# A change to a kernel

A Trainium2 kernel in Tile for eight cores. Each change is traced through the code before it is run; then its result is given, and at the end why.

## The inputs

From the reference program:

~~~python
kernel_name = 'mk_flamingo_gated_d1_seqx_r4_076500'
~~~

The reference program's inputs, by name, type and shape, before any split over the cores:

~~~text
x: bfloat16 [4, 512, 1024]
ctx_4096: bfloat16 [4, 64, 1024]
g_xattn: bfloat16 [1]
g_ffn: bfloat16 [1]
L0_xattn_Wq: bfloat16 [1024, 1024]
L0_xattn_bq: bfloat16 [1024]
L0_xattn_Wk: bfloat16 [1024, 1024]
L0_xattn_bk: bfloat16 [1024]
L0_ffn_weight: bfloat16 [1024, 1024]
L0_ffn_bias: bfloat16 [1024]
L0_ffn_gate_w: bfloat16 [8, 1024]
L0_ffn_in_channel_scale: bfloat16 [8, 1024]
L0_ffn_out_channel_scale: bfloat16 [8, 1024]
~~~

## The kernel

This version passes the check below.

~~~python
import math
from concourse import bass, mybir
from concourse.libnrt import (
    PhysicalAddress,
    get_dma_mask_from_physical,
    logical_to_physical_core_id,
)
from concourse.masks import make_identity
BF = mybir.dt.bfloat16
F32 = mybir.dt.float32
ACTF = mybir.ActivationFunctionType
ALU = mybir.AluOpType
AX = mybir.AxisListType
POOL, SP = mybir.EngineType.Pool, mybir.EngineType.SP
ENGINES = {POOL, SP, mybir.EngineType.PE, mybir.EngineType.DVE, mybir.EngineType.Activation}
D = 1024
NC8 = D // 128
EPS = 1e-5
def input_shard_spec():
    return {
        "x": ("core_a", ("core_b", "hbm"), None),
        "ctx_4096": ("core_a", None, None),
        "L0_xattn_Wq": (("core_b", "hbm"), None),
        "L0_xattn_Wk": (("core_b", "hbm"), None),
        "L0_xattn_bq": (("core_b", "hbm"),),
        "L0_xattn_bk": (("core_b", "hbm"),),
    }
def _rank(arm, r):
    base = arm.logical - arm.logical % 8
    return PhysicalAddress.from_phys(logical_to_physical_core_id(base + r, 0))
def kernel(tc, ins, outs):
    nc = tc.nc
    with tc.sbuf_pool(name="sb", bufs=1) as P, tc.psum_pool(name="ps", bufs=1) as PS:
        with tc.manual_schedule(engines=ENGINES):
            _body(tc, nc, P, PS, ins, outs[0])
def _body(tc, nc, P, PS, ins, out):
    x, ctx = ins["x"], ins["ctx_4096"]
    wq, wk = ins["L0_xattn_Wq"], ins["L0_xattn_Wk"]
    bq, bk = ins["L0_xattn_bq"], ins["L0_xattn_bk"]
    w = ins["L0_ffn_weight"]
    V, S, T, G = nc.vector, nc.scalar, nc.tensor, nc.gpsimd
    J = range(2)
    def sb(name, shape, dt=BF):
        return P.tile(shape, dt, name=name)
    def ps(tag, shape, dt, bufs):
        return PS.tile(shape, dt, name=tag, tag=tag, bufs=bufs)
    def big():
        return ps("b", [128, 512], F32, 5)
    def trp(tag="b", bufs=5):
        return ps(tag, [128, 1024], BF, bufs)
    def after(inst, dep, why):
        tc.add_manual_dep(inst.ins, dep.ins.name,
                          mybir.DependencyInfo(mybir.DependencyClass.Sync, mybir.DependencyReason.DATA), reason=why)
    ctxn = sb("ctxn", [128, D])
    nc.sync.dma_start(out=ctxn[:], in_=ctx[:, :, :].rearrange("b p d -> (b p) d"))
    wkn = sb("wkn", [128, 2, D])
    for dc in J:
        nc.sync.dma_start(out=wkn[:, dc, :], in_=wk[dc * 128:(dc + 1) * 128, :])
    xn = [sb(f"xn{j}", [128, D]) for j in J]
    wqs = sb("wqs", [128, 2, D])
    bkc = sb("bkc", [128, 2])
    bqc = sb("bqc", [128, 2])
    gg = sb("gg", [128, 2])
    gate = sb("gate", [8, D])
    mhalf = sb("mhalf", [128, 2], F32)
    V.memset(mhalf[:], -0.5)
    scr = sb("scr", [128, 2], F32)
    S.activation(scr[:], mhalf[:], ACTF.Exp)
    S.dma_start(out=gate[:], in_=ins["L0_ffn_gate_w"][:, :])
    S.dma_start(out=gg[:, 0:1], in_=ins["g_xattn"][:].unsqueeze(0).to_broadcast([128, 1]))
    S.dma_start(out=gg[:, 1:2], in_=ins["g_ffn"][:].unsqueeze(0).to_broadcast([128, 1]))
    with nc.allow_non_contiguous_dma(reason="256 bias elements"):
        S.dma_start(out=bkc[:], in_=bk[:].rearrange("(c p) -> p c", p=128))
        S.dma_start(out=bqc[:], in_=bq[:].rearrange("(c p) -> p c", p=128))
    ident = sb("ident", [128, 128])
    make_identity(nc, ident[:])
    warm = sb("warm", [128, 512])
    V.memset(warm[:], 0.0)
    onec = sb("onec", [128, 128])
    V.memset(onec[:], 1.0)
    io = sb("io", [128, 2, D])
    V.memset(io[:], 0.0)
    ctxb = sb("ctxb", [128, 2, D])
    V.memset(ctxb[:], 0.0)
    BROW = (64, 0)
    at = [sb(f"at{j}", [128, 128]) for j in J]
    e2 = [sb(f"e2{j}", [128, 128]) for j in J]
    r2m = [sb(f"r2m{j}", [128, 72]) for j in J]
    aT = [sb(f"aT{j}", [128, 128]) for j in J]
    for t in at + e2 + aT:
        V.memset(t[:], 0.0)
    def filler(n):
        wp = big()
        for _ in range(n):
            i = T.matmul(wp[:], warm[:, 0:128], warm[:], start=True, stop=True)
        return i
    wl = filler(5)
    d = nc.sync.dma_start(out=wqs[:], in_=wq[:, :].rearrange("(c p) d -> p c d", p=128))
    after(d, wl, "the entry barrier goes first")
    nc.sync.dma_start(out=xn[0][:], in_=x[0])
    wn = [sb(f"wn{i}", [128, D]) for i in J]
    wno = sb("wno", [128, D])
    wnh = sb("wnh", [128, 512])
    for arm in tc.SwitchCoreId([SP], n=128):
        g = arm.logical % 4
        nc.sync.dma_start(out=wno[:], in_=w[(4 + g) * 128:(5 + g) * 128, :])
        nc.sync.dma_start(out=wnh[:], in_=w[(2 + g % 2) * 128:(3 + g % 2) * 128, g // 2 * 512:g // 2 * 512 + 512])
    nc.sync.dma_start(out=xn[1][:], in_=x[1])
    nc.sync.dma_start(out=io[0:8, 0, :], in_=ins["L0_ffn_in_channel_scale"][:, :])
    nc.sync.dma_start(out=io[0:8, 1, :], in_=ins["L0_ffn_out_channel_scale"][:, :])
    part = [sb(f"part{j}", [128, 4, 144]) for j in J]
    rs = [sb(f"rs{j}", [128, 4, 144]) for j in J]
    msum = [sb(f"msum{j}", [128, 144]) for j in J]
    mf = [sb(f"mf{j}", [128, 4, 144]) for j in J]
    PIECES = [(j, lo, lo + 256) for j in J for lo in range(0, D, 256)]
    every = [sb(f"every{i}", [128, 8, hi - lo]) for i, (j, lo, hi) in enumerate(PIECES)]
    sA = sb("sA", [128, 2, NC8, 128])
    sH = sb("sH", [128, 4, 4, 128])
    sB = sb("sB", [128, 4, NC8, 128])
    shared = [t[:] for t in rs + mf + every] + [sB[:], sH[:]]
    with tc.collective(replica_groups=[list(range(8))], shared_outs=shared, sems=6 + 2 * len(PIECES)) as cc:
        def transposed(src, *tag):
            tp = trp(*tag)
            for c in range(NC8):
                T.transpose(tp[:, c * 128:(c + 1) * 128], src[:, c * 128:(c + 1) * 128], ident[:])
            return tp[:].rearrange("p (c k) -> p c k", k=128)
        def transposed2(dst, src):
            for h in J:
                evac(dst, halfway(src, h), h)
        def halfway(src, h):
            tp = trp()
            for k in range(4):
                c = h * 4 + k
                T.transpose(tp[:, k * 128:(k + 1) * 128], src[:, c * 128:(c + 1) * 128], ident[:])
            return tp[:, 0:512].rearrange("p (c k) -> p c k", k=128)
        def evac(dst, tpv, h):
            if h == 0:
                S.activation(dst[:, 0:4, :], tpv, ACTF.Copy)
            else:
                V.tensor_copy(dst[:, 4:8, :], tpv)
        PT = sb("PT", [128, NC8, 144])
        transposed2(PT[:, :, 8:136], ctxn)
        wkT = [sb(f"wkT{dc}", [128, NC8, 128]) for dc in J]
        for dc in J:
            transposed2(wkT[dc], wkn[:, dc, :])
        bkf = sb("bkf", [128, 2], F32)
        G.tensor_copy(bkf[:], bkc[:])
        bqb = sb("bqb", [128, 2, 128])
        G.tensor_copy(bqb[:], bqc[:].unsqueeze(2).to_broadcast([128, 2, 128]))
        tg = sb("tg", [128, 2], F32)
        S.activation(tg[:], gg[:], ACTF.Tanh)
        kT = sb("kT", [128, 2, 128])
        kfirst = None
        for dc in J:
            kps = big()
            for c in range(NC8):
                i = T.matmul(kps[:, 0:128], wkT[dc][:, c, :], PT[:, c, 8:136], start=c == 0, stop=c == NC8 - 1)
                kfirst = kfirst or i
            V.tensor_scalar(kT[:, dc, :], kps[:, 0:128], bkf[:, dc:dc + 1], None, ALU.add)
        cmp_ = big()
        for c in range(NC8):
            T.matmul(cmp_[:, 0:1], PT[:, c, 8:136], onec[:, 0:1], start=c == 0, stop=c == NC8 - 1)
        gtp = trp()
        for c in range(NC8):
            T.transpose(gtp[:, c * 8:(c + 1) * 8], gate[:, c * 128:(c + 1) * 128], ident[0:8, 0:8])
        gv = gtp[:, 0:64].rearrange("p (c e) -> p c e", e=8)
        V.tensor_copy(PT[:, :, 0:8], gv)
        V.tensor_copy(PT[:, :, 136:144], gv)
        ncm = sb("ncm", [128, 1], F32)
        V.tensor_scalar(ncm[:], cmp_[:, 0:1], -1.0 / D, None, ALU.mult)
        ctxc = sb("ctxc", [128, D])
        parts = []
        for j in J:
            for h in J:
                mps = big()
                for k in range(4):
                    c = h * 4 + k
                    for dc in range(2):
                        T.matmul(mps[:, k * 64:(k + 1) * 64], wqs[:, dc, c * 128:(c + 1) * 128],
                                 kT[:, dc, j * 64:(j + 1) * 64], start=dc == 0, stop=dc == 1)
                o = part[j][:, 2 * h:2 * h + 2, 0:128]
                mv_ = mps[:, 0:256].rearrange("p (q c) -> p q c", q=2)
                if h == 1 and j == 0:
                    V.tensor_copy(o, mv_)
                else:
                    S.activation(o, mv_, ACTF.Copy)
            cps = big()
            for dc in range(2):
                T.matmul(cps[:, 0:64], bqb[:, dc, :], kT[:, dc, j * 64:(j + 1) * 64], start=dc == 0, stop=dc == 1)
            parts.append(S.activation(part[j][:, :, 128:144], cps[:, 0:64].rearrange("p (q c) -> p q c", q=4),
                                      ACTF.Copy, scale=1.0 / 32.0))
        for i in J:
            d = nc.sync.dma_start(out=wn[i][:], in_=w[i * 128:(i + 1) * 128, :])
            after(d, parts[0], "weights travel behind the exchange")
        def loads(dep):
            for j in J:
                d = nc.sync.dma_start(out=ctxb[j * 64:j * 64 + 64, j, :], in_=ctx[j])
                after(d, dep, "these travel behind the exchange")
                nc.sync.dma_start(out=ctxb[BROW[j]:BROW[j] + 1, j, :], in_=ins["L0_ffn_bias"][:].unsqueeze(0))
        for arm in tc.SwitchCoreId([POOL], n=128):
            me = arm.logical % 8
            for j in J:
                cc.remote_dma_fused([bass.RemoteDMATransfer(
                    dma_engine_mask=0xF << (4 * q), srcs=[part[j][:, q, :]],
                    dsts=[bass.Dst(rs[j][:, me % 4, :], rid=_rank(arm, me - me % 4 + q).rid,
                                   pnc=_rank(arm, me - me % 4 + q).pnc, write_sem=cc.sems[j].sem)])
                    for q in range(4)])
        for j in J:
            cc.wait_inc(cc.sems[j], 16, acquire=[rs[j][:]])
        def rsum(j):
            rp = big()
            for k in range(4):
                T.matmul(rp[:, 0:144], ident[:], rs[j][:, k, :], start=k == 0, stop=k == 3)
            mcopy = S.activation(msum[j][:], rp[:, 0:144], ACTF.Copy)
            if j == 0:
                loads(mcopy)
        def gather4(*moves):
            for arm in tc.SwitchCoreId([POOL], n=128):
                me = arm.logical % 8
                for src, dst, sem in moves:
                    cc.remote_dma_fused([bass.RemoteDMATransfer(
                        dma_engine_mask=0xFFFF, srcs=[src[:]],
                        dsts=[bass.Dst(dst[:, me % 4], rid=_rank(arm, me ^ dx).rid, pnc=_rank(arm, me ^ dx).pnc,
                                       write_sem=sem.sem) for dx in range(4)])])
            for src, dst, sem in moves:
                cc.wait_inc(sem, 64, acquire=[dst[:]])
        xcT = [sb(f"xcT{j}", [128, NC8, 128]) for j in J]
        vv = sb("vv", [128, 2], F32)
        v1e = sb("v1e", [128, 2], F32)
        r1 = sb("r1", [128, 2], F32)
        st = [sb(f"st{j}", [128, 2, 6], F32) for j in J]
        mv = [sb(f"mv{j}", [128, 2], F32) for j in J]
        xc = [sb(f"xc{j}", [128, D]) for j in J]
        def bn(j, h):
            V.bn_stats(st[j][:, h, :], xn[j][:, h * 512:(h + 1) * 512])
        def aggr(j):
            V.bn_aggr(mv[j][:], st[j][:])
        def center(j):
            V.tensor_scalar(xc[j][:], xn[j][:], mv[j][:, 0:1], None, ALU.subtract)
        def vstat(j):
            V.tensor_scalar(vv[:, j:j + 1], mv[j][:, 1:2], EPS, 1024.0, ALU.add, ALU.mult)
            G.tensor_tensor(r1[:, j:j + 1], vv[:, j:j + 1], mhalf[:, 0:1], ALU.pow)
        def veps(j):
            V.tensor_scalar(v1e[:, j:j + 1], mv[j][:, 1:2], EPS, None, ALU.add)
        us = [None, None]
        def uxc(j):
            us[j] = ps("u", [128, 512], F32, 1)
            for c in range(NC8):
                T.matmul(us[j][:, 0:72], xcT[j][:, c, :], PT[:, c, j * 72:j * 72 + 72], start=c == 0, stop=False)
        CE = [(slice(8, 72), slice(0, 8)), (slice(0, 64), slice(64, 72))]
        rowb = sb("rowb", [128, 144], F32)
        def gates():
            for j in J:
                G.tensor_copy(at[j][:, BROW[j]:BROW[j] + 1], tg[:, 1:2])
        def rowsums():
            sums = big()
            for c in range(NC8):
                T.matmul(sums[:, 0:144], onec[:], PT[:, c, :], start=c == 0, stop=c == NC8 - 1)
            return sums
        def grams():
            gram = big()
            for c in range(NC8):
                T.matmul(gram[:, 0:144], PT[:, c, 8:136], PT[:, c, :], start=c == 0, stop=c == NC8 - 1)
            return gram
        def gram1(j):
            gw = slice(j * 72, j * 72 + 72)
            V.scalar_tensor_tensor(r2m[j][:], rowb[:, gw], ncm[:], gram[:, gw], ALU.mult, ALU.add)
        def gram2(j):
            V.tensor_scalar(r2m[j][:, CE[j][0]], r2m[j][:, CE[j][0]], 0.5, None, ALU.mult)
        tps = {}
        def signT(i):
            tps[i] = transposed(wn[i], "sg", 2)
        def sign(i):
            S.activation(sA[:, i], tps[i], ACTF.Sign)
        sown = sb("sown", [128, NC8, 128])
        shalf = sb("shalf", [128, 4, 128])
        def signown():
            S.activation(sown[:], transposed(wno, "sg", 2), ACTF.Sign)
        def halfT():
            tps["h"] = tp = trp("sg", 2)
            for c in range(4):
                T.transpose(tp[:, c * 128:(c + 1) * 128], wnh[:, c * 128:(c + 1) * 128], ident[:])
        def signhalf():
            S.activation(shalf[:], tps["h"][:, 0:512].rearrange("p (c k) -> p c k", k=128), ACTF.Sign)
        eps, s, nm, e1, es, v2, ls, eT, q, r2, cf, yT, zT, xb, os, aps, aTb = ([None, None] for _ in range(17))
        def scores(j):
            s[j] = big()
            for c in range(NC8):
                T.matmul(s[j][:, 0:64], xcT[j][:, c, :], mf[j][:, c // 2, (c % 2) * 64:(c % 2) * 64 + 64],
                         start=c == 0, stop=c == NC8 - 1)
        def soft1(j):
            sp_ = s[j]
            s[j] = sb(f"s{j}", [128, 64], F32)
            V.scalar_tensor_tensor(s[j][:].rearrange("p (q c) -> p q c", q=4),
                                   sp_[:, 0:64].rearrange("p (q c) -> p q c", q=4), r1[:, j:j + 1],
                                   mf[j][:, :, 128:144], ALU.mult, ALU.add)
        def soft2(j):
            smax(j)
            sexp(j)
        def smax(j):
            nm[j] = sb(f"nm{j}", [128, 1], F32)
            V.tensor_reduce(nm[j][:], s[j][:], AX.X, ALU.max, negate=True)
        def sexp(j):
            e1[j] = sb(f"e1{j}", [128, 64], F32)
            es[j] = sb(f"es{j}", [128, 1], F32)
            S.activation(e1[j][:], s[j][:], ACTF.Exp, bias=nm[j][:], accum_out=es[j][:])
        def soft3(j):
            V.reciprocal(es[j][:], es[j][:])
        def soft4(j):
            V.tensor_scalar(at[j][:, j * 64:j * 64 + 64], e1[j][:], es[j][:], tg[:, 0:1], ALU.mult, ALU.mult)
        def attend(j):
            tp = trp()
            T.transpose(tp[:, 0:128], at[j][:], ident[:])
            aps[j] = tp
        def attend2(j):
            o, i = aT[j][j * 64:j * 64 + 64, :], aps[j][j * 64:j * 64 + 64, 0:128]
            if j == 0:
                V.tensor_copy(o, i)
            else:
                S.activation(o, i, ACTF.Copy)
        def attend3(j):
            aTb[j] = sb(f"aTb{j}", [128, 128])
            S.activation(aTb[j][:], aps[j][:, 0:128], ACTF.Copy)
        def router1(j):
            router1a(j)
            router1b(j)
        def router1a(j):
            T.matmul(us[j][:, 0:72], aT[j][:], r2m[j][:], start=False, stop=True)
        def router1b(j):
            u = us[j]
            dj = sb(f"dj{j}", [128, 64], F32)
            v2[j] = sb(f"v2{j}", [128, 1], F32)
            V.scalar_tensor_tensor(dj[:], u[:, CE[j][0]], 2.0 / D, at[j][:, j * 64:j * 64 + 64], ALU.mult, ALU.mult,
                                   accum_out=v2[j][:])
            nl = sb(f"nl{j}", [128, 1], F32)
            V.tensor_reduce(nl[:], u[:, CE[j][1]], AX.X, ALU.max, negate=True)
            V.tensor_scalar(v2[j][:], v2[j][:], v1e[:, j:j + 1], EPS, ALU.add, ALU.max)
            r2[j] = sb(f"r2{j}", [128, 1], F32)
            G.tensor_tensor(r2[j][:], v2[j][:], mhalf[:, 0:1], ALU.pow)
            ls[j] = sb(f"ls{j}", [128, 8], F32)
            V.tensor_scalar(ls[j][:], u[:, CE[j][1]], nl[:], None, ALU.add)
        def router2(j):
            q[j] = sb(f"q{j}", [128, 1], F32)
            S.activation(e2[j][:, 0:8], ls[j][:], ACTF.Exp, scale=r2[j][:], accum_out=q[j][:])
        def route(j):
            tp = trp()
            T.transpose(tp[:, 0:128], e2[j][:], ident[:])
            eps[j] = tp
        def route2(j):
            tp = eps[j]
            eT[j] = sb(f"eT{j}", [128, 128])
            V.tensor_copy(eT[j][:], tp[:, 0:128])
        def coef(j):
            coef1(j)
            coef2(j)
            coef3(j)
        def coef1(j):
            V.reciprocal(q[j][:], q[j][:])
        def coef2(j):
            V.tensor_tensor(q[j][:], q[j][:], q[j][:], ALU.mult)
        def coef3(j):
            cf[j] = sb(f"cf{j}", [128, 1], F32)
            V.tensor_scalar(cf[j][:], q[j][:], r2[j][:], tg[:, 1:2], ALU.mult, ALU.mult)
        yps, ips = {}, {}
        def ypart(j, hf):
            yT[j] = yT[j] or sb(f"yT{j}", [128, NC8, 128])
            h4 = slice(hf * 4, (hf + 1) * 4)
            yp = big()
            yps[j, hf] = yp
            whole = j == 0
            if whole:
                T.matmul(yp[:], ident[:], xcT[j][:, h4, :].rearrange("p c t -> p (c t)"), start=True, stop=False)
            for k in range(4):
                c = hf * 4 + k
                T.matmul(yp[:, k * 128:(k + 1) * 128], ctxc[:, c * 128:(c + 1) * 128], aT[j][:],
                         start=not whole, stop=k == 3 or not whole)
        def yevac(j, hf):
            src = yps[j, hf][:].rearrange("p (c t) -> p c t", t=128)
            dst = yT[j][:, hf * 4:(hf + 1) * 4, :]
            S.activation(dst, src, ACTF.Copy)
        def yadd(j, hf):
            dst = yT[j][:, hf * 4:(hf + 1) * 4, :]
            V.tensor_tensor(dst, dst, xcT[j][:, hf * 4:(hf + 1) * 4, :], ALU.add)
        xps, ops = {}, {}
        def resid(j, hf):
            resid1(j, hf)
            resid2(j, hf)
        def resid1(j, hf):
            xb[j] = xb[j] or sb(f"xb{j}", [128, D])
            cl = slice(hf * 512, (hf + 1) * 512)
            xps[j, hf] = xp = big()
            if j == 0:
                T.matmul(xp[:], ident[:], xn[j][:, cl], start=True, stop=False)
        def resid2(j, hf):
            cl = slice(hf * 512, (hf + 1) * 512)
            xp = xps[j, hf]
            T.matmul(xp[:], aTb[j][:], ctxb[:, j, cl], start=j == 1, stop=True)
        def rescopy(j, hf):
            cl = slice(hf * 512, (hf + 1) * 512)
            xp = xps[j, hf]
            if j == 0:
                S.activation(xb[j][:, cl], xp[:], ACTF.Copy)
            else:
                V.tensor_tensor(xb[j][:, cl], xp[:], xn[j][:, cl], ALU.add)
        def scaled(j, hf):
            zT[j] = zT[j] or sb(f"zT{j}", [128, NC8, 128])
            ip = big()
            for k in range(4):
                c = hf * 4 + k
                T.matmul(ip[:, k * 128:(k + 1) * 128], io[:, 0, c * 128:(c + 1) * 128], eT[j][:], start=True, stop=True)
            ips[j, hf] = ip
        def zevac(j, hf):
            ip = ips[j, hf]
            V.tensor_tensor(zT[j][:, hf * 4:(hf + 1) * 4, :], ip[:].rearrange("p (c t) -> p c t", t=128),
                            yT[j][:, hf * 4:(hf + 1) * 4, :], ALU.mult)
        def oscale(j, hf):
            os[j] = os[j] or sb(f"os{j}", [128, D])
            cl = slice(hf * 512, (hf + 1) * 512)
            op = big()
            T.matmul(op[:], eT[j][:], io[:, 1, cl], start=True, stop=True)
            ops[j, hf] = op
        def oscopy(j, hf):
            cl = slice(hf * 512, (hf + 1) * 512)
            op = ops[j, hf]
            S.activation(os[j][:, cl], op[:], ACTF.Copy)
        fins, fps, tms = {}, {}, {}
        def ffn(i):
            j, lo, hi = PIECES[i]
            n = hi - lo
            fp = big()
            fps[i] = fp
            for c in range(NC8):
                if lo < 256:
                    sx = sA[:, lo // 128:hi // 128, c, :]
                elif lo < 512:
                    sx = sH[:, c // 4 * 2:c // 4 * 2 + 2, c % 4, :]
                else:
                    sx = sB[:, lo // 128 - 4:hi // 128 - 4, c, :]
                T.matmul(fp[:, 0:n], zT[j][:, c, :], sx, start=c == 0, stop=c == NC8 - 1)
        def fout(i):
            j, lo, hi = PIECES[i]
            n = hi - lo
            fp = fps[i]
            tm = sb(f"tm{i}", [128, n])
            V.scalar_tensor_tensor(tm[:], fp[:, 0:n], cf[j][:], os[j][:, lo:hi], ALU.mult, ALU.mult)
            tms[i] = tm
        def fadd(i):
            j, lo, hi = PIECES[i]
            n = hi - lo
            tm = tms[i]
            fin = sb(f"fin{i}", [128, n])
            V.tensor_tensor(fin[:], tm[:], xb[j][:, lo:hi], ALU.add)
            fins[i] = fin
        def sends(pieces):
            for arm in tc.SwitchCoreId([POOL], n=128):
                me = arm.logical % 8
                root = _rank(arm, 0)
                mask = [get_dma_mask_from_physical(_rank(arm, r).phys, root.phys) for r in range(8)]
                for i in pieces:
                    near, far = cc.sems[6 + 2 * i:8 + 2 * i]
                    if me:
                        cc.remote_dma(every[i][:, me, :], fins[i][:], remote_sem=far if me > 3 else near,
                                      pid=root.pnc, routing_id=root.rid, dma_engine_mask=mask[me])
                    else:
                        cc.wait_inc(near, sum(m.bit_count() for m in mask[1:4]), acquire=[every[i][:, 1:4, :]])
                        cc.wait_inc(far, sum(m.bit_count() for m in mask[4:]), acquire=[every[i][:, 4:8, :]])
        gates()
        V.tensor_scalar(ctxc[:], ctxn[:], ncm[:], None, ALU.add)
        bn(0, 0)
        bn(0, 1)
        signown()
        halfT()
        gram = grams()
        aggr(0)
        rsum(0)
        gather4((msum[0], mf[0], cc.sems[2]))
        signhalf()
        sums = rowsums()
        S.activation(rowb[:], sums[:, 0:144], ACTF.Copy)
        center(0)
        vstat(0)
        veps(0)
        bn(1, 0)
        xt0 = [halfway(xc[0], h) for h in J]
        evac(xcT[0], xt0[0], 0)
        gram1(0)
        evac(xcT[0], xt0[1], 1)
        rsum(1)
        gather4((msum[1], mf[1], cc.sems[3]), (shalf, sH, cc.sems[5]), (sown, sB, cc.sems[4]))
        signT(0)
        sign(0)
        bn(1, 1)
        scores(0)
        uxc(0)
        signT(1)
        aggr(1)
        soft1(0)
        smax(0)
        sexp(0)
        sign(1)
        center(1)
        vstat(1)
        soft3(0)
        soft4(0)
        gram2(0)
        gram1(1)
        xt1 = [halfway(xc[1], h) for h in J]
        attend(0)
        attend2(0)
        evac(xcT[1], xt1[0], 0)
        evac(xcT[1], xt1[1], 1)
        attend3(0)
        router1(0)
        ypart(0, 0)
        yevac(0, 0)
        scores(1)
        ypart(0, 1)
        uxc(1)
        soft1(1)
        smax(1)
        router2(0)
        sexp(1)
        route(0)
        yevac(0, 1)
        resid(0, 0)
        route2(0)
        soft3(1)
        coef1(0)
        soft4(1)
        gram2(1)
        coef2(0)
        rescopy(0, 0)
        scaled(0, 0)
        scaled(0, 1)
        zevac(0, 0)
        zevac(0, 1)
        attend(1)
        attend2(1)
        attend3(1)
        oscale(0, 0)
        oscopy(0, 0)
        router1a(1)
        resid1(0, 1)
        veps(1)
        router1b(1)
        router2(1)
        coef3(0)
        ffn(0)
        resid2(0, 1)
        rescopy(0, 1)
        ffn(1)
        fout(0)
        fadd(0)
        route(1)
        oscale(0, 1)
        oscopy(0, 1)
        ypart(1, 0)
        ypart(1, 1)
        route2(1)
        fout(1)
        fadd(1)
        yevac(1, 0)
        yevac(1, 1)
        ffn(2)
        coef(1)
        scaled(1, 0)
        scaled(1, 1)
        yadd(1, 0)
        fout(2)
        yadd(1, 1)
        fadd(2)
        zevac(1, 0)
        zevac(1, 1)
        ffn(3)
        fout(3)
        fadd(3)
        oscale(1, 0)
        oscopy(1, 0)
        resid(1, 0)
        rescopy(1, 0)
        ffn(4)
        fout(4)
        fadd(4)
        ffn(5)
        oscale(1, 1)
        oscopy(1, 1)
        resid(1, 1)
        fout(5)
        fadd(5)
        rescopy(1, 1)
        ffn(6)
        fout(6)
        fadd(6)
        ffn(7)
        fout(7)
        fadd(7)
        sends(range(len(PIECES)))
        for arm in tc.SwitchCoreId([SP], n=128):
            for i, (j, lo, hi) in enumerate(PIECES):
                fin, ev = fins[i], every[i]
                if arm.logical % 8 == 0:
                    nc.sync.dma_start(out=out[j, 0:128, lo:hi], in_=fin[:])
                    nc.sync.dma_start(out=out[j, 128:512, lo:hi].rearrange("(q p) d -> p q d", p=128), in_=ev[:, 1:4, :])
                    nc.sync.dma_start(out=out[2 + j, :, lo:hi].rearrange("(q p) d -> p q d", p=128), in_=ev[:, 4:8, :])
~~~

## The check

Each version is built for the chip and then run in the instruction-level simulator with its race detector on. The run must end, and the outputs must be finite and agree with the reference within bounds. A version can fail by a data race, a semaphore race, a deadlock, NaN or inf, wrong values, a read of memory that it has not written, or a refusal by the build. The simulator fills memory that was never written with NaN and refuses most reads of bytes that still belong to an earlier tile. Tile gives a tile its slot at its first write; tiles of one tag take their slots in the order in which the code first writes them, while other ready work may be reordered; a deadlock over slots is found when the kernel is built. The race detector takes semaphore waits and drains, with what follows from them, as order. Queue order serves between TensorE's matmuls and transposes, except in the row-tile case below; on another engine it does not order a compute instruction's write after an earlier compute instruction's read, whatever the distance. It also counts as data races, when nothing orders them, two engines on one PSUM bank and 32-partition quadrant, reads included; two matmuls from different row tiles of one tiling mode into one bank and quadrant; and two Pool instructions in which different Q7 cores both read or both write the same 16 partitions, the cores being counted from each operand's start partition. A wait on an engine's compute instruction covers its earlier compute instructions. Most reads of SBUF or PSUM bytes last written under another tensor's name are refused, padding included.

## Change 1, to the kernel above

~~~diff
--- before.py
+++ after.py
@@ -94,20 +94,18 @@
         for _ in range(n):
             i = T.matmul(wp[:], warm[:, 0:128], warm[:], start=True, stop=True)
         return i
-    wl = filler(5)
-    d = nc.sync.dma_start(out=wqs[:], in_=wq[:, :].rearrange("(c p) d -> p c d", p=128))
-    after(d, wl, "the entry barrier goes first")
+    filler(3)
     nc.sync.dma_start(out=xn[0][:], in_=x[0])
+    for h in J:
+        cl = slice(h * 512, (h + 1) * 512)
+        nc.sync.dma_start(out=wqs[:, :, cl], in_=wq[:, cl].rearrange("(c p) d -> p c d", p=128))
+    nc.sync.dma_start(out=xn[1][:], in_=x[1])
     wn = [sb(f"wn{i}", [128, D]) for i in J]
     wno = sb("wno", [128, D])
     wnh = sb("wnh", [128, 512])
     for arm in tc.SwitchCoreId([SP], n=128):
         g = arm.logical % 4
-        nc.sync.dma_start(out=wno[:], in_=w[(4 + g) * 128:(5 + g) * 128, :])
         nc.sync.dma_start(out=wnh[:], in_=w[(2 + g % 2) * 128:(3 + g % 2) * 128, g // 2 * 512:g // 2 * 512 + 512])
-    nc.sync.dma_start(out=xn[1][:], in_=x[1])
-    nc.sync.dma_start(out=io[0:8, 0, :], in_=ins["L0_ffn_in_channel_scale"][:, :])
-    nc.sync.dma_start(out=io[0:8, 1, :], in_=ins["L0_ffn_out_channel_scale"][:, :])
     part = [sb(f"part{j}", [128, 4, 144]) for j in J]
     rs = [sb(f"rs{j}", [128, 4, 144]) for j in J]
     msum = [sb(f"msum{j}", [128, 144]) for j in J]
@@ -138,6 +136,24 @@
                 S.activation(dst[:, 0:4, :], tpv, ACTF.Copy)
             else:
                 V.tensor_copy(dst[:, 4:8, :], tpv)
+        xcT = [sb(f"xcT{j}", [128, NC8, 128]) for j in J]
+        vv = sb("vv", [128, 2], F32)
+        v1e = sb("v1e", [128, 2], F32)
+        r1 = sb("r1", [128, 2], F32)
+        st = [sb(f"st{j}", [128, 2, 6], F32) for j in J]
+        mv = [sb(f"mv{j}", [128, 2], F32) for j in J]
+        xc = [sb(f"xc{j}", [128, D]) for j in J]
+        def bn(j, h):
+            V.bn_stats(st[j][:, h, :], xn[j][:, h * 512:(h + 1) * 512])
+        def aggr(j):
+            V.bn_aggr(mv[j][:], st[j][:])
+        def center(j):
+            V.tensor_scalar(xc[j][:], xn[j][:], mv[j][:, 0:1], None, ALU.subtract)
+        def vstat(j):
+            V.tensor_scalar(vv[:, j:j + 1], mv[j][:, 1:2], EPS, 1024.0, ALU.add, ALU.mult)
+            G.tensor_tensor(r1[:, j:j + 1], vv[:, j:j + 1], mhalf[:, 0:1], ALU.pow)
+        def veps(j):
+            V.tensor_scalar(v1e[:, j:j + 1], mv[j][:, 1:2], EPS, None, ALU.add)
         PT = sb("PT", [128, NC8, 144])
         transposed2(PT[:, :, 8:136], ctxn)
         wkT = [sb(f"wkT{dc}", [128, NC8, 128]) for dc in J]
@@ -147,8 +163,6 @@
         G.tensor_copy(bkf[:], bkc[:])
         bqb = sb("bqb", [128, 2, 128])
         G.tensor_copy(bqb[:], bqc[:].unsqueeze(2).to_broadcast([128, 2, 128]))
-        tg = sb("tg", [128, 2], F32)
-        S.activation(tg[:], gg[:], ACTF.Tanh)
         kT = sb("kT", [128, 2, 128])
         kfirst = None
         for dc in J:
@@ -156,7 +170,12 @@
             for c in range(NC8):
                 i = T.matmul(kps[:, 0:128], wkT[dc][:, c, :], PT[:, c, 8:136], start=c == 0, stop=c == NC8 - 1)
                 kfirst = kfirst or i
-            V.tensor_scalar(kT[:, dc, :], kps[:, 0:128], bkf[:, dc:dc + 1], None, ALU.add)
+            if dc == 0:
+                S.activation(kT[:, dc, :], kps[:, 0:128], ACTF.Identity, bias=bkf[:, dc:dc + 1])
+                bn(0, 0)
+            else:
+                V.tensor_scalar(kT[:, dc, :], kps[:, 0:128], bkf[:, dc:dc + 1], None, ALU.add)
+                bn(0, 1)
         cmp_ = big()
         for c in range(NC8):
             T.matmul(cmp_[:, 0:1], PT[:, c, 8:136], onec[:, 0:1], start=c == 0, stop=c == NC8 - 1)
@@ -164,10 +183,11 @@
         for c in range(NC8):
             T.transpose(gtp[:, c * 8:(c + 1) * 8], gate[:, c * 128:(c + 1) * 128], ident[0:8, 0:8])
         gv = gtp[:, 0:64].rearrange("p (c e) -> p c e", e=8)
-        V.tensor_copy(PT[:, :, 0:8], gv)
-        V.tensor_copy(PT[:, :, 136:144], gv)
+        S.activation(PT[:, :, 0:8], gv, ACTF.Copy)
+        S.activation(PT[:, :, 136:144], gv, ACTF.Copy)
+        tg = sb("tg", [128, 2], F32)
+        S.activation(tg[:], gg[:], ACTF.Tanh)
         ncm = sb("ncm", [128, 1], F32)
-        V.tensor_scalar(ncm[:], cmp_[:, 0:1], -1.0 / D, None, ALU.mult)
         ctxc = sb("ctxc", [128, D])
         parts = []
         for j in J:
@@ -189,14 +209,17 @@
                 T.matmul(cps[:, 0:64], bqb[:, dc, :], kT[:, dc, j * 64:(j + 1) * 64], start=dc == 0, stop=dc == 1)
             parts.append(S.activation(part[j][:, :, 128:144], cps[:, 0:64].rearrange("p (q c) -> p q c", q=4),
                                       ACTF.Copy, scale=1.0 / 32.0))
+        for arm in tc.SwitchCoreId([SP], n=128):
+            g = arm.logical % 4
+            d = nc.sync.dma_start(out=wno[:], in_=w[(4 + g) * 128:(5 + g) * 128, :])
+            after(d, parts[1], "these travel behind the exchange")
         for i in J:
-            d = nc.sync.dma_start(out=wn[i][:], in_=w[i * 128:(i + 1) * 128, :])
-            after(d, parts[0], "weights travel behind the exchange")
-        def loads(dep):
-            for j in J:
-                d = nc.sync.dma_start(out=ctxb[j * 64:j * 64 + 64, j, :], in_=ctx[j])
-                after(d, dep, "these travel behind the exchange")
-                nc.sync.dma_start(out=ctxb[BROW[j]:BROW[j] + 1, j, :], in_=ins["L0_ffn_bias"][:].unsqueeze(0))
+            nc.sync.dma_start(out=wn[i][:], in_=w[i * 128:(i + 1) * 128, :])
+        nc.sync.dma_start(out=io[0:8, 0, :], in_=ins["L0_ffn_in_channel_scale"][:, :])
+        nc.sync.dma_start(out=io[0:8, 1, :], in_=ins["L0_ffn_out_channel_scale"][:, :])
+        for j in J:
+            nc.sync.dma_start(out=ctxb[j * 64:j * 64 + 64, j, :], in_=ctx[j])
+            nc.sync.dma_start(out=ctxb[BROW[j]:BROW[j] + 1, j, :], in_=ins["L0_ffn_bias"][:].unsqueeze(0))
         for arm in tc.SwitchCoreId([POOL], n=128):
             me = arm.logical % 8
             for j in J:
@@ -211,9 +234,7 @@
             rp = big()
             for k in range(4):
                 T.matmul(rp[:, 0:144], ident[:], rs[j][:, k, :], start=k == 0, stop=k == 3)
-            mcopy = S.activation(msum[j][:], rp[:, 0:144], ACTF.Copy)
-            if j == 0:
-                loads(mcopy)
+            S.activation(msum[j][:], rp[:, 0:144], ACTF.Copy)
         def gather4(*moves):
             for arm in tc.SwitchCoreId([POOL], n=128):
                 me = arm.logical % 8
@@ -224,24 +245,6 @@
                                        write_sem=sem.sem) for dx in range(4)])])
             for src, dst, sem in moves:
                 cc.wait_inc(sem, 64, acquire=[dst[:]])
-        xcT = [sb(f"xcT{j}", [128, NC8, 128]) for j in J]
-        vv = sb("vv", [128, 2], F32)
-        v1e = sb("v1e", [128, 2], F32)
-        r1 = sb("r1", [128, 2], F32)
-        st = [sb(f"st{j}", [128, 2, 6], F32) for j in J]
-        mv = [sb(f"mv{j}", [128, 2], F32) for j in J]
-        xc = [sb(f"xc{j}", [128, D]) for j in J]
-        def bn(j, h):
-            V.bn_stats(st[j][:, h, :], xn[j][:, h * 512:(h + 1) * 512])
-        def aggr(j):
-            V.bn_aggr(mv[j][:], st[j][:])
-        def center(j):
-            V.tensor_scalar(xc[j][:], xn[j][:], mv[j][:, 0:1], None, ALU.subtract)
-        def vstat(j):
-            V.tensor_scalar(vv[:, j:j + 1], mv[j][:, 1:2], EPS, 1024.0, ALU.add, ALU.mult)
-            G.tensor_tensor(r1[:, j:j + 1], vv[:, j:j + 1], mhalf[:, 0:1], ALU.pow)
-        def veps(j):
-            V.tensor_scalar(v1e[:, j:j + 1], mv[j][:, 1:2], EPS, None, ALU.add)
         us = [None, None]
         def uxc(j):
             us[j] = ps("u", [128, 512], F32, 1)
@@ -465,51 +468,52 @@
                         cc.wait_inc(near, sum(m.bit_count() for m in mask[1:4]), acquire=[every[i][:, 1:4, :]])
                         cc.wait_inc(far, sum(m.bit_count() for m in mask[4:]), acquire=[every[i][:, 4:8, :]])
         gates()
-        V.tensor_scalar(ctxc[:], ctxn[:], ncm[:], None, ALU.add)
-        bn(0, 0)
-        bn(0, 1)
-        signown()
         halfT()
-        gram = grams()
+        signhalf()
         aggr(0)
+        center(0)
+        vstat(0)
+        V.tensor_scalar(ncm[:], cmp_[:, 0:1], -1.0 / D, None, ALU.mult)
+        xt0 = [halfway(xc[0], h) for h in J]
+        evac(xcT[0], xt0[0], 0)
+        evac(xcT[0], xt0[1], 1)
         rsum(0)
         gather4((msum[0], mf[0], cc.sems[2]))
-        signhalf()
+        bn(1, 0)
+        bn(1, 1)
+        aggr(1)
         sums = rowsums()
         S.activation(rowb[:], sums[:, 0:144], ACTF.Copy)
-        center(0)
-        vstat(0)
+        center(1)
+        vstat(1)
+        gram = grams()
+        rsum(1)
+        gram1(0)
+        gram1(1)
+        xt1 = [halfway(xc[1], h) for h in J]
+        evac(xcT[1], xt1[0], 0)
+        evac(xcT[1], xt1[1], 1)
+        gram2(0)
+        gram2(1)
         veps(0)
-        bn(1, 0)
-        xt0 = [halfway(xc[0], h) for h in J]
-        evac(xcT[0], xt0[0], 0)
-        gram1(0)
-        evac(xcT[0], xt0[1], 1)
-        rsum(1)
+        veps(1)
+        scores(0)
+        uxc(0)
+        signown()
         gather4((msum[1], mf[1], cc.sems[3]), (shalf, sH, cc.sems[5]), (sown, sB, cc.sems[4]))
+        soft1(0)
+        smax(0)
+        V.tensor_scalar(ctxc[:], ctxn[:], ncm[:], None, ALU.add)
+        sexp(0)
         signT(0)
         sign(0)
-        bn(1, 1)
-        scores(0)
-        uxc(0)
         signT(1)
-        aggr(1)
-        soft1(0)
-        smax(0)
-        sexp(0)
-        sign(1)
-        center(1)
-        vstat(1)
         soft3(0)
         soft4(0)
-        gram2(0)
-        gram1(1)
-        xt1 = [halfway(xc[1], h) for h in J]
         attend(0)
         attend2(0)
-        evac(xcT[1], xt1[0], 0)
-        evac(xcT[1], xt1[1], 1)
         attend3(0)
+        sign(1)
         router1(0)
         ypart(0, 0)
         yevac(0, 0)
@@ -527,7 +531,6 @@
         soft3(1)
         coef1(0)
         soft4(1)
-        gram2(1)
         coef2(0)
         rescopy(0, 0)
         scaled(0, 0)
@@ -541,7 +544,6 @@
         oscopy(0, 0)
         router1a(1)
         resid1(0, 1)
-        veps(1)
         router1b(1)
         router2(1)
         coef3(0)
~~~

### Trace

1. The hunks, in order.
   - `filler(5)` becomes `filler(3)`, and the `after(d, wl, ...)` edge goes. `wqs` loads in two column halves. `xn[1]` moves up. `wno` and the `io` loads leave this place.
   - `xcT`, `vv`, `v1e`, `r1`, `st`, `mv`, `xc` and `bn`…`veps` are defined earlier.
   - `tg` moves after the `PT` gate copies.
   - `kT[:, 0]` is written by ScalarE with `ACTF.Identity`. `bn(0, h)` sits beside the two `kT` writes.
   - The gate copies into `PT` move to ScalarE. The `ncm` operation moves much later.
   - `wno` loads in an SP switch behind `parts[1]`; `wn`, `io`, `ctxb` and the bias rows follow. `loads` is removed.
   - The main sequence is reordered: `signown` late, both `bn` sets early, `xt1` early, `ctxc` late, `gram2` and `veps(1)` early.

2. `wqs` halves: `wqs[:, :, cl]` is [128, 2, 512], and `wq[:, cl]` is [256, 512], rearranged to [128, 2, 512]. For h=0 the columns are 0..511, and for h=1 they are 512..1023. Every byte is written before `mps` uses `wqs[:, dc, c*128:...]`, since c=7 ends at 1024. The innermost run is contiguous, so no special permission is involved. This closes.

3. Does losing the `wl` edge drop an order that data needs? The edge came from matmuls into `wp`, which nobody reads, to a DMA into `wqs`; there is no common memory. The stated reason is timing of the entry barrier, which `tc.collective` still makes. No data order is lost.

4. Is the new bias operand legal? `S.activation(kT[:, dc, :], kps[:, 0:128], ACTF.Identity, bias=bkf[:, dc:dc + 1])` has a [128,1] fp32 pointer bias in SBUF and reads PSUM. The Trainium skill's ScalarE page allows per-partition bias pointers and PSUM operands, and lists identity among its functions. The arithmetic is kps + bkf, as before. `bkf` is written by `G.tensor_copy` above, a tracked dependency. Legal and equal in value.

5. Gate copies: ScalarE reads `gtp` (bf16, PSUM) and writes `PT[:, :, 0:8]` and `PT[:, :, 136:144]` in SBUF. PSUM reads of bf16 are legal on ScalarE. `cmp_` reads columns 8..135 only, so nothing overlaps. `PT` is next read in full by `rowsums` and `grams`, behind tracked waits. `tg` is written after, yet before `gates()` reads `tg[:, 1:2]`. Closed.

6. Does the late `ncm` starve tag "b", which has 5 slots? Number `cmp_` 0. Then `gtp` 1, `mps` 2 and 3, `cps` 4, `mps` 5 and 6, `cps` 7, `xt0` 8 and 9. If slots rotate, tile 5 needs tile 0 released, so the reader must not depend on tile 5 or later.
   VectorE before `ncm`: `kT[:, 1]`, `bn(0, 1)`, the copy of tile 3 (j=0, h=1), `aggr(0)`, `center(0)` and the vector half of `vstat(0)`. None touches tile 5 or above; `xn[0]` comes from an early SP load. VectorE reaches `ncm` and releases the slot. If slots come from any free one, four remain and each has a prompt reader. No cycle.

7. Tag "b" onward: `rp` 10, `sums` 11, `gram` 12, `rp` 13, `xt1` 14 and 15, `scores(0)` 16. Tile 12 is held until `gram1(1)` on VectorE, which needs `rowb`. On ScalarE the order is `xcT[0]` evacuation, `msum[0]`, `rowb`, `msum[1]`, `xcT[1]` evacuation; `rowb` needs only tile 11. Tile 17, `attend(0)`, comes after `soft4(0)`, itself after `gram1(1)` in VectorE order. Tile 16 is freed by `soft1(0)`. No waiting loop.

8. Tags "sg" (2) and "u" (1). The "sg" order is `halfT`, `signown`, `signT(0)`, `signT(1)`. The third needs `signhalf` done and the fourth needs `signown`'s Sign done; both come earlier on ScalarE. `sign(1)` is later but holds only its own slot, and no further "sg" tile follows. For "u", `uxc(0)` precedes `router1(0)`, which precedes `uxc(1)`; unchanged.

9. Does SP hang on `parts[1]`? `parts[1]` needs `kT` (`wkn`, `ctxn`), `bqb`, and ScalarE's earlier copies including `mps`, hence `wqs`. All of those are loaded on SP or ScalarE before the `wno` switch. `signown`, the only `wno` reader, is far after `parts[1]` on ScalarE. The edge inside the arm is a wait on an outside instruction, as the remote DMAs in the Pool arms already wait on `part`. No cycle.

10. Do the `ctxb` and `io` loads still follow the zeroing memsets? Both memsets stand earlier in code on VectorE, and the loads overlap them, so tracking inserts the waits. `ctxb` rows for j=0 are 0..63 plus row 64, and for j=1 rows 64..127 plus row 0; the DMAs are disjoint. `resid2` and `scaled` come later and wait.

11. The exchanges: does the second gather close a loop across cores? Pool order is: part sends, waits on sems 0 and 1, `gates`, `vstat(0)` power, gather of `msum[0]`, `vstat(1)` power, second gather. The second needs `sown`, whose transposes follow `scores(0)` and `uxc(0)` on TensorE; `scores(0)` needs only `mf[0]` from the first gather. The first needs only `msum[0]` on each peer. The waits stay 16 and 64, with 4 senders × 16 for 64, on unchanged semaphores. Consistent.

12. First reads of moved values. `gram1` reads `rowb`, `ncm` and `gram`, all issued before. `ctxc` is written after `smax(0)` and first read in `ypart(0, 0)`. `gram2(1)` precedes `router1a(1)`; `veps(1)` precedes `router1b(1)`. `r1[:, 0:1]` is written by Pool before `soft1(0)`. `wnh` is loaded before `halfT`. Each closes by code order plus tracked waits.

13. Races on shared banks or Pool partitions: `aps[0]` has a VectorE reader and a ScalarE reader, serialized by bank tracking; `gram` has VectorE only and `gtp` ScalarE only. Pool operations all start at partition 0, so the same cores own the same partitions.

14. Weighing: no certain fault was found. The riskiest new access is the delayed read `V.tensor_scalar(ncm[:], cmp_[:, 0:1], ...)` that keeps a "b" slot; step 6 closes it, as VectorE reaches it without tile 5. A small residue lies in the manual dependency inside the SP arm. The forecast is a pass.

Verdict before the run: it passes the check (chance of passing: 86 in 100).

### Result

The version passed the check.

## Why change 1 passed

A near version read memory that it had not written, or went out of bounds:

~~~text
concourse.bass_interp.WorkerFailure: Worker process crashed during simulation: 1 (exit code 1), 2 (exit code 1), 3 (exit code 1), 4 (exit code 1), 5 (exit code 1), 6 (exit code 1), 7 (exit code 1), 8 (exit code 1)
Worker 1 raised RuntimeError: Attempt to read data for sbuf tensor sown_859 (id: 74) accessed memory that's uninitialized
(The other workers' errors are in this exception's `raised`, and on stderr.)
~~~

From that version to this one:

~~~diff
--- before.py
+++ after.py
@@ -489,5 +489,4 @@
         gram = grams()
         rsum(1)
-        gather4((msum[1], mf[1], cc.sems[3]), (shalf, sH, cc.sems[5]), (sown, sB, cc.sems[4]))
         gram1(0)
         gram1(1)
@@ -502,4 +501,5 @@
         uxc(0)
         signown()
+        gather4((msum[1], mf[1], cc.sems[3]), (shalf, sH, cc.sems[5]), (sown, sB, cc.sems[4]))
         soft1(0)
         smax(0)
~~~

The riskiest move is `signown()`, which went from before the first gather to after `uxc(0)`. The second gather sends `sown` as the source of `(sown, sB, cc.sems[4])`, so its remote DMA must be traced after the activation that writes `sown`.

Tile derives waits from accesses already traced. A send written before the first write of `sown` has no writer to wait for and reads bytes nobody wrote. The near version had the `gather4((msum[1], ...), (shalf, ...), (sown, ...))` line directly after `rsum(1)`, ahead of `signown()`. Its run stopped with "sbuf tensor sown_859 ... accessed memory that's uninitialized". The two versions differ only in the place of that one line.

Here `signown()` is immediately followed by the gather. `shalf` is written by `signhalf()` and `msum[1]` by `rsum(1)`, both earlier. `sown`'s Sign reads transposes that follow `scores(0)`, which needs only `mf[0]` from the first gather. `cc.wait_inc` in `gather4` only declares the count and holds no engine; the first gather needs only `msum[0]` on each core and is sent ahead of the later one, so the later gather closes no loop between cores.

The deciding rule comes from the code's order and the message.

On a chip. No chip run of this version is shown, and a pass in the simulator leaves that open.

The trace in hindsight. The forecast was right. Step 11 bears on the deciding place, saying the second gather "needs `sown`, whose transposes follow `scores(0)` and `uxc(0)`", but beyond the counts it tests only for a cross-core loop. It never says that `signown()` is written before that gather, and step 12's list of moved first reads leaves `sown` out.

Step 11 is false in "waits on sems 0 and 1" as part of Pool order: `cc.wait_inc` by default executes nothing on Pool. The absence of a loop still holds.

Step 13's "Pool operations all start at partition 0" agrees with the printed tiles. The pass settles the doubt in step 14 about the manual dependency in the SP arm.

To carry over. When a producer is moved later in a Tile kernel, check each remote send of its buffer: the send must be written after every write of the bytes that it is to send, not only the buffer's first, since a send does not wait for a writer written after it.
